# A change to a kernel

A Trainium2 kernel in raw Bass. Each change is traced through the code before it is run; then its result is given, and at the end why.

## The kernel

This version passes the check below.

~~~python
from contextlib import ExitStack
import concourse.bass as bass
from concourse import mybir
F32 = mybir.dt.float32
F32R = mybir.dt.float32r
I32 = mybir.dt.int32
ALU = mybir.AluOpType
ACT = mybir.ActivationFunctionType
AX_X = mybir.AxisListType.X
P = 128
FIELDS = 39
DIM = 16
BATCH = 1024
SIZE = 128
HALF = SIZE // 2
TILE = 512
SAMPLES = TILE // DIM
TILES = BATCH // SAMPLES
GROUPS = P // FIELDS
SLOTS = -(-FIELDS * SAMPLES // P)
FULL = FIELDS * SAMPLES // SLOTS
ROTATIONS = FIELDS // 2 + 1
C0 = -(-ROTATIONS // GROUPS)
C0_ROWS = [P] * C0
FRONT = FIELDS - C0
BACK = slice(GROUPS * FRONT, P)
BACK_ROWS = P - GROUPS * FRONT
AGAIN = -(-(FRONT + BACK_ROWS - FIELDS) * SAMPLES // SLOTS)
assert BACK_ROWS >= C0 - 1 + ROTATIONS and C0 * GROUPS >= ROTATIONS
C1 = -(-FIELDS // 2)
C1_ROWS = [P] * C1
QUARTER = P // 4
UNIT = 4
NATIVE, OWN, POOL, STACKED = range(4)
UNITS = {
    "0a": (OWN, 0, 3), "0b": (NATIVE, 3, C0),
    "1a": (NATIVE, 12, 16), "1b": (POOL, 0, 4), "1c": (OWN, 8, 12), "1d": (POOL, 4, 8),
    "1e": (NATIVE, 16, C1 - 1), "1s": (STACKED, C1 - 1, C1),
    "2a": (NATIVE, 12, 16), "2b": (POOL, 0, 4), "2c": (NATIVE, 8, 12), "2d": (POOL, 4, 8),
    "2e": (NATIVE, 16, C1 - 1), "2s": (STACKED, C1 - 1, C1),
}
SPLIT = [3, 12, 8]
SPREAD = {
    "p": (0, [[j, 4 + j, 8 + j, 12 + j] for j in range(4)]),
    "q": (4, [[16 + j, 20 + j, 24 + j, 28 + j] for j in range(4)]),
    "r": (8, [[32, 34, 36, 35], [33, 38, 37, 37]]),
}
SPREAD_CHUNKS = 10
READS = {
    "a": [("p", j, False) for j in range(4)], "b": [("q", j, False) for j in range(4)],
    "c": [("p", j, True) for j in range(4)], "d": [("q", j, True) for j in range(4)],
    "e": [("r", 0, False), ("r", 1, False), ("r", 0, True), ("r", 1, True)],
}
START, END = "start", "end"
FORMED = (["0a", "0b", "1a", "1b", "1c", "1d", "1e"],
          ["0a", "0b", "2b", "2a", "2c", "2d", "1a", "1b", "2e", "1c", "1d", "1e"],
          ["2b", "2a", "2d", "2c", "2e"])
HIGHS = (["0a", "1b", "1c", "1d", "1s"],
         ["0a", "2b", "2d", "1b", "2s", "1c", "1d", "1s"],
         ["2b", "2d", "2s"])
OWN_LOWS = (["0a", "1c", "1s"],
            ["0a", "2s", "1c", "1s"],
            ["2s"])
POOL_LOWS = (["1b", "1d"],
             ["2b", "2d", "1b", "1d"],
             ["2b", "2d"])
TAKEN = (["0b", "0a", "1a", "1b", "1c", "1e", "1d", "1s"],
         ["0b", "0a", "2a", "2c", "2b", "1a", "2d", "2e", "2s", "1b", "1c", "1e", "1d", "1s"],
         ["2a", "2c", "2b", "2d", "2e", "2s"])
RING = 4
POOL_RING = 2
def count(steps, t, unit=None, kinds=range(4), ago=0):
    start, turn, end = steps
    def of_kinds(units):
        return sum(UNITS[u][0] in kinds for u in units)
    def upto(units):
        return of_kinds(units[:units.index(unit) + 1]) if unit else 0
    if t is START:
        return upto(start)
    if t is END:
        return of_kinds(start) + of_kinds(turn) * (TILES - 1 - ago) + upto(turn if ago else end)
    return of_kinds(start) + upto(turn) - of_kinds(turn) * ago + t * of_kinds(turn)
def slot(t, unit):
    return (count(FORMED, t if t is START or t is END else 0, unit) - 1) % RING
assert len(FORMED[1]) % RING == 0
assert [UNITS[u][0] for u in FORMED[0][1 - RING:]] == [UNITS[u][0] for u in FORMED[1][1 - RING:]]
H1 = 512
H2 = 256
CTX = 16
TOP_LOADS = 11
WRITES = 3
M1 = H1 // P
M2 = H2 // P
BANK = 512
NH = BATCH // BANK
Z_COLS = (slice(0, BANK), slice(BANK, BATCH - SAMPLES), slice(BATCH - SAMPLES, BATCH))
def tower(nc, table, ids, offsets, ctx_t, w0a, w0b, w1, w2, b0, b1, b2, wt1, bt1, wt2, bt2, wt3, out):
    with ExitStack() as ctx:
        def sb(name, shape, dt=F32):
            return ctx.enter_context(nc.sbuf_tensor(name, shape, dt))
        def sem(name):
            return ctx.enter_context(nc.semaphore(name))
        x0_dram = nc.dram_tensor("x0_rows", [1 + TILES * 2 * FIELDS, TILE], F32, kind="Internal").ap()
        ids_sb = sb("ids_sb", [P, TILES * SLOTS], I32)
        offsets_sb = sb("offsets_sb", [P, SLOTS], I32)
        rows_sb = sb("rows_sb", [P, 2, SLOTS], I32)
        gathered = sb("gathered", [P, 2, SLOTS * DIM])
        x0_rep = sb("x0_rep", [P, TILE])
        prod = sb("prod", [P, RING, UNIT, TILE])
        own_hi = sb("own_hi", [P, UNIT, TILE], F32R)
        own_lo = sb("own_lo", [P, UNIT, TILE], F32R)
        pool_hi = sb("pool_hi", [P, POOL_RING, UNIT, TILE], F32R)
        pool_lo = sb("pool_lo", [P, POOL_RING, UNIT, TILE], F32R)
        stacked = sb("stacked", [P, TILE], F32R)
        direct01 = sb("direct01", [P, TILE])
        direct2 = sb("direct2", [P, TILE])
        w0_sb = sb("w0_sb", [P, C0, SIZE])
        w1_sb = sb("w1_sb", [P, C1 - 1 - SPLIT[1], SIZE])
        w2_sb = sb("w2_sb", [P, C1 - 1 - SPLIT[2], SIZE])
        w0_hi = sb("w0_hi", [P, SPLIT[0], SIZE], F32R)
        w0_lo = sb("w0_lo", [P, SPLIT[0], SIZE], F32R)
        w1_hi = sb("w1_hi", [P, SPLIT[1], SIZE], F32R)
        w1_lo = sb("w1_lo", [P, SPLIT[1], SIZE], F32R)
        w2_hi = sb("w2_hi", [P, SPLIT[2], SIZE], F32R)
        w2_lo = sb("w2_lo", [P, SPLIT[2], SIZE], F32R)
        ws_hi = sb("ws_hi", [P, 2, SIZE], F32R)
        ws_lo = sb("ws_lo", [HALF, 2, SIZE], F32R)
        b0_sb = sb("b0_sb", [P, 1])
        b1_sb = sb("b1_sb", [P, 1])
        b2_sb = sb("b2_sb", [P, 1])
        z = sb("z", [P, 2, BATCH])
        wt1_sb = sb("wt1_sb", [P, 2, H1])
        wt1c_sb = sb("wt1c_sb", [3 * CTX, H1])
        wt2_sb = sb("wt2_sb", [P, M1, H2])
        wt3_sb = sb("wt3_sb", [P, M2])
        bt1_sb = sb("bt1_sb", [P, M1])
        bt2_sb = sb("bt2_sb", [P, M2])
        def staged(slot, rows, chunks):
            return prod[0:rows, slot, :, :].rearrange("p u n -> p (u n)")[:, 0:chunks * SIZE].rearrange(
                "p (c s) -> p c s", s=SIZE)
        w1_staged, w2_staged, w0b_staged = staged(0, P, SPLIT[1]), staged(1, P, SPLIT[2]), staged(2, P, C0)
        ws_staged = staged(3, P, 2)
        with ExitStack() as passing:
            x0_rot = passing.enter_context(
                nc.sbuf_tensor("x0_rot", [P, C0, TILE], F32))
            x0_spread = passing.enter_context(
                nc.sbuf_tensor("x0_spread", [P, 2, SPREAD_CHUNKS, TILE], F32))
        z_hi = sb("z_hi", [P, 2, BATCH], F32R)
        ctx_parts = sb("ctx_parts", [3 * CTX, BATCH], F32R)
        wt1c_parts = sb("wt1c_parts", [3 * CTX, H1], F32R)
        h1_hi0 = sb("h1_hi0", [P, M1, BANK], F32R)
        h1 = sb("h1", [P, M1, BANK])
        ctx_sb = sb("ctx_sb", [3 * CTX, BATCH])
        h1_lo0 = sb("h1_lo0", [P, M1, BANK], F32R)
        h1_hi1 = sb("h1_hi1", [P, M1, BANK], F32R)
        h1_lo1 = sb("h1_lo1", [P, M1, BANK], F32R)
        h1_hi, h1_lo = (h1_hi0, h1_hi1), (h1_lo0, h1_lo1)
        own_hi_flat = own_hi[:, :, :].rearrange("p u n -> p (u n)")
        wt1_hi = own_hi_flat[:, 0:2 * H1].rearrange("p (c n) -> p c n", c=2)
        wt1_lo = own_hi_flat[:, 2 * H1:4 * H1].rearrange("p (c n) -> p c n", c=2)
        z_lo = own_lo[:, :, :].rearrange("p u n -> p (u n)").rearrange("p (c n) -> p c n", c=2)
        wt2_hi, wt2_lo = (x[:, 0, :, :].rearrange("p u n -> p (u n)")[:, 0:M1 * H2].rearrange(
            "p (c n) -> p c n", c=M1) for x in (pool_hi, pool_lo))
        wt1c_hi = x0_rep[0:3 * CTX, :].bitcast(F32R)
        h2 = prod[:, 1, :, :].rearrange("p (m h) n -> p m h n", h=NH)
        y = prod[0:1, 0, 0:NH, :]
        ps = ctx.enter_context(nc.psum_tensor("ps", [P, 8, BANK], F32))
        ps0, ps1, ps2 = (ps[:, i, :] for i in range(3))
        rep_ps = ps[:, 3, :]
        x1 = (ps[:, 4, :], ps[:, 6, :])
        x2 = (ps[:, 5, :], ps[:, 7, :])
        stacked_ps = ps[0:HALF, 7, :]
        BANKS1 = ((6, 0, 3, 4), (0, 1, 5, 2))
        BANKS2 = ((6, 7), (3, 4))
        BANKS3 = (6, 3)
        ids_loaded = sem("ids_loaded")
        rows_ready = sem("rows_ready")
        rows_seen = sem("rows_seen")
        tile_gathered = [sem("tile_gathered_" + half) for half in ("even", "odd")]
        x0_written = [sem("x0_written_" + half) for half in ("even", "odd")]
        rep_loaded = sem("rep_loaded")
        rep_ready = sem("rep_ready")
        rows_in_hbm = sem("rows_in_hbm")
        rot_loaded = {unit: sem("rot_loaded_" + unit) for unit in ("0a", "0b")}
        spread_loaded = {(letter, half): sem("spread_loaded_" + letter + ("_even", "_odd")[half])
                         for letter in SPREAD for half in range(2)}
        w0_loaded = sem("w0_loaded")
        w0b_loaded = sem("w0b_loaded")
        w0_ready = sem("w0_ready")
        w1_loaded = sem("w1_loaded")
        w2_loaded = sem("w2_loaded")
        ws_loaded = sem("ws_loaded")
        whi_ready = sem("whi_ready")
        wlo_ready = sem("wlo_ready")
        biases_loaded = sem("biases_loaded")
        top_loaded = sem("top_loaded")
        prod_ready = sem("prod_ready")
        half_ready = sem("half_ready")
        hi_ready = sem("hi_ready")
        stacked_hi_ready = sem("stacked_hi_ready")
        own_lo_ready = sem("own_lo_ready")
        pool_lo_ready = sem("pool_lo_ready")
        used = {NATIVE: sem("native_used"), OWN: sem("own_used"), POOL: sem("pool_used"),
                STACKED: sem("stacked_used")}
        x1_ready = sem("x1_ready")
        x1_swapped = sem("x1_swapped")
        x2_ready = sem("x2_ready")
        x2_swapped = sem("x2_swapped")
        direct0_ready = sem("direct0_ready")
        direct1_ready = sem("direct1_ready")
        direct2_ready = sem("direct2_ready")
        sum01_done = sem("sum01_done")
        sum2_done = sem("sum2_done")
        z_hi_ready = sem("z_hi_ready")
        z_lo_ready = sem("z_lo_ready")
        top_hi_ready = sem("top_hi_ready")
        top_lo_ready = sem("top_lo_ready")
        h1_done = sem("h1_done")
        h1_hi_ready = sem("h1_hi_ready")
        h1_lo_ready = sem("h1_lo_ready")
        h2_done = sem("h2_done")
        h2_ready = sem("h2_ready")
        y_done = sem("y_done")
        y_ready = sem("y_ready")
        out_written = sem("out_written")
        def x0_rows(t, first, pattern):
            return bass.AP(tensor=x0_dram.tensor, offset=t * (2 * FIELDS * TILE) + (TILE + first), ap=pattern)
        block = ctx.enter_context(nc.Block())
        @block.gpsimd
        def _(pool):
            def low_parts(t, unit):
                _, first, end = UNITS[unit]
                i = POOL_LOWS[0 if t is START else 1].index(unit) % POOL_RING
                pool.wait_ge(hi_ready, count(HIGHS, t, unit, (OWN, POOL)))
                nc.gpsimd.tensor_tensor(pool_lo[:, i, 0:end - first, :], prod[:, slot(t, unit), 0:end - first, :],
                                        pool_hi[:, i, 0:end - first, :].bitcast(F32), ALU.subtract
                                        ).then_inc(pool_lo_ready, 1)
            def look_up(tile, half):
                nc.gpsimd.tensor_tensor(rows_sb[:, half, :], ids_sb[:, bass.ds(tile * SLOTS, SLOTS)], offsets_sb[:],
                                        ALU.add).then_inc(rows_ready, 1)
            def gather(tile, half, first, end):
                if first == 0:
                    pool.wait_ge(rows_ready, tile + 1)
                    pool.sem_inc(rows_seen, 1)
                for j in range(first, end):
                    nc.gpsimd.indirect_dma_start(
                        gathered[:, half, DIM * j:DIM * (j + 1)], None, table[:, :],
                        bass.IndirectOffsetOnAxis(ap=rows_sb[:, half, j:j + 1], axis=0),
                    ).then_inc(tile_gathered[half], 16)
            def rows_free(tile, half):
                pool.wait_ge(x0_written[half], 8 * WRITES * (tile - half))
            EARLY, MIDWAY = 7, 9
            pool.wait_ge(ids_loaded, 32)
            for tile in range(2):
                look_up(tile, tile)
                gather(tile, tile, 0, SLOTS)
            rows_free(2, 0)
            look_up(2, 0)
            low_parts(START, "1b")
            gather(2, 0, 0, SLOTS)
            rows_free(3, 1)
            look_up(3, 1)
            low_parts(START, "1d")
            gather(3, 1, 0, EARLY)
            def turn(t, half):
                low_parts(t, "2b")
                gather(t + 3, 1 - half, EARLY, MIDWAY)
                low_parts(t, "2d")
                low_parts(t, "1b")
                gather(t + 3, 1 - half, MIDWAY, SLOTS)
                rows_free(t + 4, half)
                look_up(t + 4, half)
                low_parts(t, "1d")
                gather(t + 4, half, 0, EARLY)
            with pool.Fori(0, TILES - 5, 2) as t:
                for half in range(2):
                    turn(t + half, half)
            with pool.Fori(TILES - 4, TILES - 3) as t:
                low_parts(t, "2b")
                gather(t + 3, 1, EARLY, MIDWAY)
                low_parts(t, "2d")
                low_parts(t, "1b")
                gather(t + 3, 1, MIDWAY, SLOTS)
                low_parts(t, "1d")
            with pool.Fori(TILES - 3, TILES - 1) as t:
                for unit in POOL_LOWS[1]:
                    low_parts(t, unit)
            for unit in POOL_LOWS[2]:
                low_parts(END, unit)
        @block.sync
        def _(sp):
            sp.dma_start(ids_sb[:], ids).then_inc(ids_loaded, 16)
            sp.dma_start(offsets_sb[:], offsets).then_inc(ids_loaded, 16)
            sp.dma_start(w0_sb[:], w0a).then_inc(w0_loaded, 16)
            sp.dma_start(w0b_staged, w0b).then_inc(w0b_loaded, 16)
            for i, w, w_staged, w_sb, loaded in ((1, w1, w1_staged, w1_sb, w1_loaded),
                                                 (2, w2, w2_staged, w2_sb, w2_loaded)):
                whole = w[0:(C1 - 1) * P, :].rearrange("(c p) s -> p c s", p=P)
                sp.dma_start(w_staged, whole[:, 0:SPLIT[i], :]).then_inc(loaded, 16)
                sp.dma_start(w_sb[:, :, :], whole[:, SPLIT[i]:, :]).then_inc(loaded, 16)
                for g in range(2):
                    sp.dma_start(ws_staged[HALF * g:HALF * (g + 1), i - 1, :], w[(C1 - 1) * P:, :]
                                 ).then_inc(ws_loaded, 16)
            for b, b_sb in ((b0, b0_sb), (b1, b1_sb), (b2, b2_sb)):
                sp.dma_start(b_sb[:], b.rearrange("(s a) -> s a", a=1)).then_inc(biases_loaded, 16)
            def write_x0(tile, half):
                sp.wait_ge(tile_gathered[half], 8 * SLOTS * (tile - half + 2))
                n = SLOTS * DIM
                sp.dma_start(x0_rows(tile, 0, [[n, AGAIN], [FIELDS * TILE, 2], [1, n]]),
                             gathered[0:AGAIN, half, :].unsqueeze(1).to_broadcast([AGAIN, 2, n])
                             ).then_inc(x0_written[half], 16)
                sp.dma_start(x0_rows(tile, AGAIN * n, [[n, FULL - AGAIN], [1, n]]), gathered[AGAIN:FULL, half, :]
                             ).then_inc(x0_written[half], 16)
                rest = FIELDS * TILE - FULL * n
                sp.dma_start(x0_rows(tile, FULL * n, [[rest, 1], [1, rest]]), gathered[FULL:FULL + 1, half, 0:rest]
                             ).then_inc(x0_written[half], 16)
            def load_rotations(t):
                sp.dma_start(x0_rep[0:BACK.start, :], x0_rows(t, 0, [[TILE, FRONT], [0, GROUPS], [1, TILE]])
                             ).then_inc(rep_loaded, 16)
                sp.dma_start(x0_rep[BACK, :], x0_rows(t, FRONT * TILE, [[TILE, BACK_ROWS], [1, TILE]])
                             ).then_inc(rep_loaded, 16)
                for unit in ("0a", "0b"):
                    _, c, end = UNITS[unit]
                    n = (end - c) * TILE
                    sp.dma_start(x0_rot[0:BACK.start, c:end, :],
                                 x0_rows(t, c * TILE, [[TILE, FRONT], [C0 * TILE, GROUPS], [1, n]])
                                 ).then_inc(rot_loaded[unit], 16)
                    sp.dma_start(x0_rot[BACK, c:end, :], x0_rows(t, (FRONT + c) * TILE, [[0, BACK_ROWS], [1, n]])
                                 ).then_inc(rot_loaded[unit], 16)
            def load_spread(t, letter, half):
                first, fields = SPREAD[letter]
                for quarter in range(4):
                    rows = slice(QUARTER * quarter, QUARTER * (quarter + 1))
                    field, step = fields[0][quarter], fields[1][quarter] - fields[0][quarter]
                    sp.dma_start(x0_spread[rows, half, first:first + len(fields), :],
                                 x0_rows(t, field * TILE, [[0, QUARTER], [step * TILE, len(fields)], [1, TILE]])
                                 ).then_inc(spread_loaded[letter, half], 16)
            def reload_spread(t, letter, half):
                last_unit = {"p": "2c", "q": "2d", "r": "2e"}[letter]
                sp.wait_ge(prod_ready, count(FORMED, t, last_unit))
                load_spread(t + 2, letter, half)
            def reload_rotations(tile, half, turn):
                sp.wait_ge(x0_written[half], 8 * WRITES * (tile - half + 2))
                sp.sem_inc(rows_in_hbm, 1)
                sp.wait_ge(prod_ready, count(FORMED, turn, "0b"))
                load_rotations(tile)
            write_x0(0, 0)
            sp.wait_ge(x0_written[0], 16 * WRITES)
            load_rotations(0)
            for letter in SPREAD:
                load_spread(0, letter, 0)
            write_x0(1, 1)
            for i in range(3):
                sp.dma_start(wt1c_sb[CTX * i:CTX * (i + 1)], wt1[2 * P:, :]).then_inc(top_loaded, 16)
            for dst, src in ((wt1_sb[:], wt1[0:2 * P, :].rearrange("(c p) n -> p c n", p=P)),
                             (wt2_sb[:], wt2.rearrange("(c p) n -> p c n", p=P)),
                             (wt3_sb[:], wt3), (bt1_sb[:], bt1), (bt2_sb[:], bt2)):
                sp.dma_start(dst, src).then_inc(top_loaded, 16)
            reload_rotations(1, 1, START)
            sp.wait_ge(x0_written[1], 16 * WRITES)
            for letter in SPREAD:
                load_spread(1, letter, 1)
            write_x0(2, 0)
            def reload(t, half, write=True):
                reload_rotations(t + 2, half, t)
                for letter in SPREAD:
                    reload_spread(t, letter, half)
                if write:
                    write_x0(t + 3, 1 - half)
            with sp.Fori(0, TILES - 5, 2) as t:
                reload(t, 0)
                reload(t + 1, 1)
            reload(TILES - 4, 0)
            reload(TILES - 3, 1, write=False)
            sp.wait_ge(prod_ready, count(FORMED, TILES - 2, "2e"))
            for i in range(3):
                sp.dma_start(ctx_sb[CTX * i:CTX * (i + 1)], ctx_t).then_inc(top_loaded, 16)
            sp.wait_ge(y_ready, NH)
            sp.dma_start(out.rearrange("(h b) a -> a h b", h=NH), y).then_inc(out_written, 16)
            sp.wait_ge(out_written, 16)
        @block.vector
        def _(dve):
            dve.sem_inc(sum01_done, 1)
            dve.sem_inc(sum2_done, 1)
            dve.wait_ge(w0_loaded, 16)
            dve.wait_ge(w0b_loaded, 16)
            nc.vector.tensor_tensor(w0_sb[:], w0_sb[:], w0b_staged, ALU.add).then_inc(w0_ready, 1)
            for i, (w, w_hi, w_lo) in enumerate(((w0_sb[:, 0:SPLIT[0], :], w0_hi, w0_lo),
                                                 (w1_staged, w1_hi, w1_lo), (w2_staged, w2_hi, w2_lo),
                                                 (ws_staged[0:HALF], ws_hi[0:HALF], ws_lo))):
                dve.wait_ge(whi_ready, i + 1)
                nc.vector.tensor_tensor(w_lo[:], w, w_hi[:].bitcast(F32), ALU.subtract).then_inc(wlo_ready, 1)
            dve.wait_ge(wlo_ready, 4)
            def products(t, unit, chunk_rows, left, right, half=None):
                units = FORMED[0] if t is START else FORMED[1] + FORMED[2 if t is END else 1]
                place = len(units) - 1 - units[::-1].index(unit) - RING
                if place >= 0:
                    holder = units[place]
                    ago = int(t is not START and place < len(FORMED[1]))
                    if UNITS[holder][0] == NATIVE:
                        dve.wait_ge(used[NATIVE], count(TAKEN, t, holder, [NATIVE], ago))
                    elif UNITS[holder][0] == OWN:
                        dve.wait_ge(own_lo_ready, count(OWN_LOWS, t, holder, ago=ago))
                    else:
                        dve.wait_ge(pool_lo_ready, count(POOL_LOWS, t, holder, ago=ago))
                    if holder[1] == "e":
                        dve.wait_ge(own_lo_ready, count(OWN_LOWS, t, holder[0] + "s", ago=ago))
                _, first, end = UNITS[unit]
                end += unit[1] == "e"
                full = sum(chunk_rows[c] == chunk_rows[0] for c in range(first, end))
                parts = ((first, full), (first + full, end - first - full))
                if unit[1] == "e":
                    parts = ((first, UNIT // 2), (first + UNIT // 2, UNIT // 2))
                if half is not None:
                    parts = ((first + half * UNIT // 2, UNIT // 2),)
                for c, m in parts:
                    if m:
                        rows = chunk_rows[c]
                        last = nc.vector.tensor_tensor(prod[0:rows, slot(t, unit), c - first:c - first + m, :],
                                                       left(rows, c, m), right(rows, c, m), ALU.mult)
                last.then_inc(half_ready if half == 0 else prod_ready, 1)
            def low_parts(t, unit, rows=P):
                _, first, end = UNITS[unit]
                dve.wait_ge(hi_ready, count(HIGHS, t, unit, (OWN, POOL)))
                nc.vector.tensor_tensor(own_lo[0:rows, 0:end - first, :], prod[0:rows, slot(t, unit), 0:end - first, :],
                                        own_hi[0:rows, 0:end - first, :].bitcast(F32), ALU.subtract
                                        ).then_inc(own_lo_ready, 1)
            def stacked_low_parts(t, unit=None):
                i = slot(t, unit[0] + "e") if unit else slot(START, "1e")
                dve.wait_ge(stacked_hi_ready, 2 * count(HIGHS, t, unit, (STACKED,)))
                nc.vector.tensor_tensor(stacked[HALF:P, :], prod[0:HALF, i, UNIT - 1, :],
                                        stacked_ps, ALU.subtract).then_inc(own_lo_ready, 1)
            def same(x):
                return lambda rows, c, m: x[0:rows, :].unsqueeze(1).to_broadcast([rows, m, TILE])
            def chunks_of(x):
                return lambda rows, c, m: x[0:rows, c:c + m, :]
            def layer0(t, tile):
                dve.wait_ge(rep_ready, tile + 1)
                for unit in ("0a", "0b"):
                    dve.wait_ge(rot_loaded[unit], 32 * (tile + 1))
                    products(t, unit, C0_ROWS, chunks_of(x0_rot), same(rep_ps))
                    if unit == "0a" and t is not START:
                        stacked_low_parts(t)
                low_parts(t, "0a")
            def form(t, tile, place, unit, x, half=None):
                reads = READS[unit[1]]
                first = UNITS[unit][1]
                letter, _, swapped = reads[0]
                if x is x1 and not swapped:
                    dve.wait_ge(spread_loaded[letter, place], 32 * (tile - place + 2))
                def spread(rows, c, m):
                    c = SPREAD[letter][0] + reads[c - first][1]
                    return x0_spread[0:rows, place, c:c + m, :]
                def factor(rows, c, m):
                    return same(x[reads[c - first][2]])(rows, c, m)
                products(t, unit, C1_ROWS, spread, factor, half)
            def form_first(t, tile, place):
                form(t, tile, place, "2a", x2, half=0)
                form(t, tile, place, "2b", x2)
                form(t, tile, place, "2a", x2, half=1)
            def sum_dims(z_out, src):
                return nc.vector.tensor_reduce(z_out, src.rearrange("p (b d) -> p b d", d=DIM), AX_X, ALU.add)
            def sum01(t):
                dve.wait_ge(direct0_ready, t + 1)
                dve.wait_ge(direct1_ready, t + 1)
                sum_dims(z[:, 0, bass.ds(t * SAMPLES, SAMPLES)], direct01[:, :]).then_inc(sum01_done, 1)
            def sum2(t):
                dve.wait_ge(direct2_ready, t + 2)
                sum_dims(z[:, 1, bass.ds(t * SAMPLES, SAMPLES)], direct2[:, :]).then_inc(sum2_done, 1)
            layer0(START, 0)
            dve.wait_ge(x1_ready, 2)
            for unit in ("1a", "1b", "1c", "1d"):
                if unit == "1c":
                    dve.wait_ge(x1_swapped, 4)
                form(START, 0, 0, unit, x1)
            low_parts(START, "1c")
            form(START, 0, 0, "1e", x1)
            dve.wait_ge(pool_lo_ready, 1)
            def turn(t, half):
                layer0(t, t + 1)
                dve.wait_ge(x2_ready, 2 * (t + 1))
                form_first(t, t, half)
                dve.wait_ge(x2_swapped, 4 * (t + 1))
                form(t, t, half, "2c", x2)
                form(t, t, half, "2d", x2)
                sum01(t)
                dve.wait_ge(x1_ready, 2 * (t + 2))
                form(t, t + 1, 1 - half, "1a", x1)
                form(t, t + 1, 1 - half, "1b", x1)
                form(t, t, half, "2e", x2)
                dve.wait_ge(x1_swapped, 4 * (t + 2))
                form(t, t + 1, 1 - half, "1c", x1)
                stacked_low_parts(t, "2s")
                form(t, t + 1, 1 - half, "1d", x1)
                low_parts(t, "1c")
                form(t, t + 1, 1 - half, "1e", x1)
                sum2(t)
            with dve.Fori(0, TILES - 2, 2) as t:
                turn(t, 0)
                turn(t + 1, 1)
            with dve.Fori(TILES - 2, TILES - 1) as t:
                turn(t, 0)
            last = TILES - 1
            stacked_low_parts(END)
            def low(dst, src, hi):
                return nc.vector.tensor_tensor(dst, src, hi.bitcast(F32), ALU.subtract)
            def z_low_parts(i):
                cols = Z_COLS[i]
                dve.wait_ge(z_hi_ready, i + 1)
                low(z_lo[:, :, cols], z[:, :, cols], z_hi[:, :, cols]).then_inc(z_lo_ready, 1)
            dve.wait_ge(top_hi_ready, 1)
            low(wt1c_parts[0:2 * CTX, :], wt1c_sb[0:2 * CTX, :], wt1c_hi[0:2 * CTX, :]).then_inc(top_lo_ready, 1)
            dve.wait_ge(top_hi_ready, 2)
            rows = slice(2 * CTX, 3 * CTX)
            low(ctx_parts[rows, :], ctx_sb[rows, :], ctx_parts[rows, :]).then_inc(top_lo_ready, 1)
            dve.wait_ge(top_hi_ready, 5)
            low(wt1_lo, wt1_sb[:], wt1_hi).then_inc(top_lo_ready, 1)
            z_low_parts(0)
            dve.wait_ge(x2_ready, 2 * TILES)
            form_first(END, last, 1)
            dve.wait_ge(x2_swapped, 4 * TILES)
            for unit in ("2d", "2c", "2e"):
                form(END, last, 1, unit, x2)
            stacked_low_parts(END, "2s")
            sum01(last)
            def h1_low_parts(n):
                for m in range(M1):
                    dve.wait_ge(h1_hi_ready, 2 * (M1 * n + m + 1))
                    low(h1_lo[n][:, m, :], h1[:, m, :], h1_hi[n][:, m, :]).then_inc(h1_lo_ready, 1)
            h1_low_parts(0)
            dve.wait_ge(top_hi_ready, 6)
            low(wt2_lo, wt2_sb[:], wt2_hi).then_inc(top_lo_ready, 1)
            z_low_parts(1)
            sum2(last)
            z_low_parts(2)
            h1_low_parts(1)
            for n in range(NH):
                dve.wait_ge(y_done, n + 1)
                nc.vector.tensor_copy(y[:, n, :], ps[0:1, BANKS3[n], :]).then_inc(y_ready, 1)
        @block.tensor
        def _(pe):
            LAYERS = ((C0_ROWS, w0_sb, 0, w0_hi, w0_lo, ps0),
                      (C1_ROWS, w1_sb, SPLIT[1], w1_hi, w1_lo, ps1),
                      (C1_ROWS, w2_sb, SPLIT[2], w2_hi, w2_lo, ps2))
            def contract(t, unit):
                layer = int(unit[0])
                chunk_rows, w_native, native_first, w_hi, w_lo, out_ps = LAYERS[layer]
                of_layer = [u for u in TAKEN[0 if t is START else 2 if t is END else 1] if u[0] == unit[0]]
                start, stop = unit == of_layer[0], unit == of_layer[-1]
                kind, first, end = UNITS[unit]
                if unit == "2a":
                    pe.wait_ge(half_ready, TILES if t is END else t + 1)
                elif kind == NATIVE:
                    pe.wait_ge(prod_ready, count(FORMED, t, unit))
                elif kind == POOL:
                    pe.wait_ge(pool_lo_ready, count(POOL_LOWS, t, unit))
                else:
                    pe.wait_ge(own_lo_ready, count(OWN_LOWS, t, unit))
                if kind == STACKED:
                    nc.tensor.matmul(out_ps, ws_hi[:, layer - 1, :], stacked[:, :], start=start, stop=False)
                    mm = nc.tensor.matmul(out_ps, ws_lo[:, layer - 1, :], stacked[0:HALF, :], start=False, stop=stop)
                    mm.then_inc(used[STACKED], 1)
                    return
                i = (count(POOL_LOWS, t if t is START or t is END else 0, unit) - 1) % POOL_RING if kind == POOL else 0
                for c in range(first, end):
                    rows = slice(0, chunk_rows[c])
                    begin, finish = start and c == first, stop and c == end - 1
                    if unit == "2a" and c == first + UNIT // 2:
                        pe.wait_ge(prod_ready, count(FORMED, t, unit))
                    if kind == NATIVE:
                        mm = nc.tensor.matmul(out_ps, w_native[rows, c - native_first, :],
                                              prod[rows, slot(t, unit), c - first, :], start=begin, stop=finish)
                    else:
                        hi, lo = ((own_hi[rows, c - first, :], own_lo[rows, c - first, :]) if kind == OWN else
                                  (pool_hi[rows, i, c - first, :], pool_lo[rows, i, c - first, :]))
                        nc.tensor.matmul(out_ps, w_hi[rows, c, :], lo, start=begin, stop=False)
                        nc.tensor.matmul(out_ps, w_lo[rows, c, :], hi, start=False, stop=False)
                        mm = nc.tensor.matmul(out_ps, w_hi[rows, c, :], hi, start=False, stop=finish)
                mm.then_inc(used[kind], 1)
            pe.wait_ge(w0_ready, 1)
            pe.wait_ge(wlo_ready, 4)
            pe.wait_ge(w1_loaded, 32)
            pe.wait_ge(w2_loaded, 32)
            def keep_busy(n):
                for _ in range(n):
                    nc.tensor.matmul(ps2, w0_sb[:, 0, :], w0_sb[:, 0:TILE // SIZE, :].rearrange(
                        "p c s -> p (c s)"), start=True, stop=True)
            pe.wait_ge(x0_written[0], 16 * WRITES)
            keep_busy(9)
            for unit in TAKEN[0]:
                if unit == "1a":
                    keep_busy(4)
                elif unit == "1b":
                    keep_busy(5)
                contract(START, unit)
            with pe.Fori(0, TILES - 1) as t:
                for unit in TAKEN[1]:
                    if unit == "0b":
                        pe.wait_ge(direct0_ready, t + 1)
                    elif unit == "2a":
                        pe.wait_ge(direct2_ready, t + 1)
                    elif unit == "1a":
                        pe.wait_ge(direct1_ready, t + 1)
                    contract(t, unit)
            def mlp1(n):
                cols = slice(BANK * n, BANK * (n + 1))
                for m in range(M1):
                    outs = slice(P * m, P * (m + 1))
                    bank = ps[:, BANKS1[n][m], :]
                    for c in range(2):
                        nc.tensor.matmul(bank, wt1_hi[:, c, outs], z_lo[:, c, cols], start=(c == 0), stop=False)
                        nc.tensor.matmul(bank, wt1_lo[:, c, outs], z_hi[:, c, cols], start=False, stop=False)
                        nc.tensor.matmul(bank, wt1_hi[:, c, outs], z_hi[:, c, cols], start=False, stop=False)
                    nc.tensor.matmul(bank, wt1c_parts[:, outs], ctx_parts[:, cols],
                                     start=False, stop=True).then_inc(h1_done, 1)
            def mlp2(n):
                for m in range(M2):
                    outs = slice(P * m, P * (m + 1))
                    bank = ps[:, BANKS2[n][m], :]
                    for c in range(M1):
                        pe.wait_ge(h1_lo_ready, M1 * n + (M1 if n == 0 else c + 1))
                        nc.tensor.matmul(bank, wt2_hi[:, c, outs], h1_lo[n][:, c, :], start=(c == 0), stop=False)
                        nc.tensor.matmul(bank, wt2_lo[:, c, outs], h1_hi[n][:, c, :], start=False, stop=False)
                        mm = nc.tensor.matmul(bank, wt2_hi[:, c, outs], h1_hi[n][:, c, :],
                                              start=False, stop=(c == M1 - 1))
                    mm.then_inc(h2_done, 1)
            def mlp3(n):
                for c in range(M2):
                    pe.wait_ge(h2_ready, M2 * n + c + 1)
                    mm = nc.tensor.matmul(ps[0:1, BANKS3[n], :], wt3_sb[:, c:c + 1], h2[:, c, n, :],
                                          start=(c == 0), stop=(c == M2 - 1))
                mm.then_inc(y_done, 1)
            pe.wait_ge(z_lo_ready, 1)
            pe.wait_ge(top_lo_ready, 3)
            pe.wait_ge(top_hi_ready, 5)
            mlp1(0)
            pe.wait_ge(direct2_ready, TILES)
            for unit in TAKEN[2]:
                contract(END, unit)
            pe.wait_ge(top_lo_ready, 4)
            mlp2(0)
            pe.wait_ge(z_lo_ready, 3)
            mlp1(1)
            mlp3(0)
            mlp2(1)
            mlp3(1)
        @block.scalar
        def _(act):
            def relu(dst, src, bias):
                return nc.scalar.activation(dst, src, ACT.Relu, bias=bias)
            def copy(dst, src):
                return nc.scalar.activation(dst, src, ACT.Copy)
            LOW, HIGH = slice(0, HALF), slice(HALF, SIZE)
            def high_parts(t, unit, rows=P):
                kind, first, end = UNITS[unit]
                formed = unit[0] + "e" if kind == STACKED else unit
                act.wait_ge(prod_ready, count(FORMED, t, formed))
                ring = POOL_RING if kind == POOL else 1
                n = count(TAKEN, t if t is START or t is END else 0, unit, [kind])
                if n > ring:
                    act.wait_ge(used[kind], count(TAKEN, t, unit, [kind]) - ring)
                if kind == STACKED:
                    src = prod[:, slot(t, formed), UNIT - 1, :]
                    for dst in (stacked_ps.bitcast(F32R), stacked[0:HALF, :]):
                        copy(dst, src[0:HALF, :]).then_inc(stacked_hi_ready, 1)
                    return
                hi = own_hi if kind == OWN else pool_hi[:, (n - 1) % POOL_RING, :, :]
                dst, src = hi[0:rows, 0:end - first, :], prod[0:rows, slot(t, unit), 0:end - first, :]
                copy(dst, src).then_inc(hi_ready, 1)
            def copy_rep(tile):
                act.wait_ge(rep_loaded, 32 * (tile + 1))
                copy(rep_ps, x0_rep[:, :]).then_inc(rep_ready, 1)
            def next_factor(out_ps, bias, x, x_ready):
                for half in (LOW, HIGH):
                    relu(x[0][half, :], out_ps[LOW, :], bias[LOW, :]).then_inc(x_ready, 1)
            def swapped_factor(out_ps, bias, x, x_swapped):
                for quarter in range(4):
                    dst = slice(QUARTER * quarter, QUARTER * (quarter + 1))
                    src = slice(QUARTER, HALF) if quarter % 2 == 0 else slice(0, QUARTER)
                    relu(x[1][dst, :], out_ps[src, :], bias[src, :]).then_inc(x_swapped, 1)
            def direct_outputs(tile, out_ps, bias, direct, direct_ready):
                act.wait_ge(sum01_done, tile + 1)
                relu(direct, out_ps[HIGH, :], bias[HIGH, :]).then_inc(direct_ready, 1)
            def factor1(t):
                act.wait_ge(used[OWN], count(TAKEN, t, "0a", [OWN]))
                next_factor(ps0, b0_sb, x1, x1_ready)
            def factor1_swapped():
                swapped_factor(ps0, b0_sb, x1, x1_swapped)
            def direct0(tile):
                direct_outputs(tile, ps0, b0_sb, direct01[LOW, :], direct0_ready)
            def outputs1(t, tile):
                act.wait_ge(used[STACKED], count(TAKEN, t, None, [STACKED]))
                next_factor(ps1, b1_sb, x2, x2_ready)
                swapped_factor(ps1, b1_sb, x2, x2_swapped)
            def direct1(tile):
                direct_outputs(tile, ps1, b1_sb, direct01[HIGH, :], direct1_ready)
            def outputs2(t, tile):
                act.wait_ge(used[STACKED], count(TAKEN, t, "2s", [STACKED]))
                act.wait_ge(sum2_done, tile + 1)
                relu(direct2[:, :], ps2, b2_sb[:, :]).then_inc(direct2_ready, 1)
            act.sem_inc(direct2_ready, 1)
            act.wait_ge(w0_ready, 1)
            copy(w0_hi[:], w0_sb[:, 0:SPLIT[0], :]).then_inc(whi_ready, 1)
            act.wait_ge(w1_loaded, 32)
            copy(w1_hi[:], w1_staged).then_inc(whi_ready, 1)
            act.wait_ge(w2_loaded, 32)
            copy(w2_hi[:], w2_staged).then_inc(whi_ready, 1)
            act.wait_ge(ws_loaded, 64)
            copy(ws_hi[:], ws_staged).then_inc(whi_ready, 1)
            act.wait_ge(biases_loaded, 16 * 3)
            copy_rep(0)
            high_parts(START, "0a")
            factor1(START)
            factor1_swapped()
            direct0(0)
            high_parts(START, "1b")
            high_parts(START, "1c")
            high_parts(START, "1d")
            copy_rep(1)
            high_parts(START, "1s")
            def turn(t, last=False):
                high_parts(t, "0a")
                outputs1(t, t)
                high_parts(t, "2b")
                direct1(t)
                factor1(t)
                high_parts(t, "2d")
                factor1_swapped()
                direct0(t + 1)
                high_parts(t, "1b")
                high_parts(t, "2s")
                high_parts(t, "1c")
                high_parts(t, "1d")
                outputs2(t, t)
                if not last:
                    copy_rep(t + 2)
                high_parts(t, "1s")
            with act.Fori(0, TILES - 2) as t:
                turn(t)
            turn(TILES - 2, last=True)
            act.wait_ge(top_loaded, 16 * TOP_LOADS)
            copy(wt1c_hi, wt1c_sb[:]).then_inc(top_hi_ready, 1)
            copy(ctx_parts[:, :], ctx_sb[:]).then_inc(top_hi_ready, 1)
            act.wait_ge(top_lo_ready, 1)
            for rows in (slice(0, CTX), slice(2 * CTX, 3 * CTX)):
                copy(wt1c_parts[rows, :], wt1c_hi[rows, :].bitcast(F32)).then_inc(top_hi_ready, 1)
            act.wait_ge(used[OWN], count(TAKEN, END, None, [OWN]))
            copy(wt1_hi, wt1_sb[:]).then_inc(top_hi_ready, 1)
            def z_high_parts(cols):
                copy(z_hi[:, :, cols], z[:, :, cols]).then_inc(z_hi_ready, 1)
            act.wait_ge(sum01_done, TILES)
            act.wait_ge(sum2_done, TILES)
            z_high_parts(Z_COLS[0])
            def h1_outputs(n, m):
                act.wait_ge(h1_done, M1 * n + m + 1)
                if n:
                    act.wait_ge(h1_lo_ready, M1)
                for dst in (h1, h1_hi[n]):
                    relu(dst[:, m, :], ps[:, BANKS1[n][m], :], bt1_sb[:, m:m + 1]).then_inc(h1_hi_ready, 1)
            def h2_outputs(n):
                for m in range(M2):
                    act.wait_ge(h2_done, M2 * n + m + 1)
                    relu(h2[:, m, n, :], ps[:, BANKS2[n][m], :], bt2_sb[:, m:m + 1]).then_inc(h2_ready, 1)
            outputs1(END, TILES - 1)
            direct1(TILES - 1)
            z_high_parts(Z_COLS[1])
            high_parts(END, "2b")
            h1_outputs(0, 0)
            high_parts(END, "2d")
            h1_outputs(0, 1)
            h1_outputs(0, 2)
            high_parts(END, "2s")
            h1_outputs(0, 3)
            act.wait_ge(used[POOL], count(TAKEN, END, "2b", [POOL]))
            copy(wt2_hi, wt2_sb[:]).then_inc(top_hi_ready, 1)
            outputs2(END, TILES - 1)
            act.wait_ge(sum01_done, TILES + 1)
            act.wait_ge(sum2_done, TILES + 1)
            z_high_parts(Z_COLS[2])
            h2_outputs(0)
            for m in range(M1):
                h1_outputs(1, m)
            h2_outputs(1)
def kernel(**inputs):
    import numpy as np
    import concourse.bacc as bacc
    from concourse.bass_utils import run_bass_kernel_spmd
    a = {k: np.asarray(v) for k, v in inputs.items()}
    tables = [a[f"tbl_{f}"] for f in range(FIELDS)]
    starts = np.cumsum([0] + [t.shape[0] for t in tables[:-1]]).astype(np.int32)
    place = np.minimum(np.arange(P * SLOTS), FIELDS * SAMPLES - 1)
    ids = a["ids"].reshape(TILES, SAMPLES, FIELDS).transpose(0, 2, 1).reshape(TILES, FIELDS * SAMPLES)
    ids = ids[:, place].reshape(TILES, P, SLOTS).transpose(1, 0, 2).reshape(P, TILES * SLOTS)
    offsets = starts[place // SAMPLES].reshape(P, SLOTS)
    w0 = a["L0_rec_w0"]
    w0a = np.zeros((P, C0, SIZE), np.float32)
    w0b = np.zeros((P, C0, SIZE), np.float32)
    for i in range(FIELDS):
        for r in range(ROTATIONS):
            k = (i + r) % FIELDS
            p, c = (GROUPS * i + r // C0, r % C0) if i < FRONT else (BACK.start + i - FRONT + r, i - FRONT)
            w0a[p, c] = w0[i, k]
            if r:
                w0b[p, c] = w0[k, i]
    def paired(w, layer):
        def rows(letter, chunk, swapped):
            return np.concatenate([w[field, QUARTER * h:QUARTER * (h + 1)] for field, h in
                                   zip(SPREAD[letter][1][chunk], (1, 0, 1, 0) if swapped else (0, 1, 0, 1))])
        chunks = {first + n: rows(*read) for u, (kind, first, end) in UNITS.items()
                  if u[0] == layer and kind != STACKED
                  for n, read in enumerate(READS[u[1]][0:end - first])}
        return np.concatenate([chunks[c] for c in range(C1 - 1)] + [rows(*READS["e"][-1])[0:HALF]])
    host = {
        "table": np.concatenate(tables, axis=0),
        "ids": ids, "offsets": offsets,
        "ctx_t": a["dense_ctx"].T,
        "w0a": w0a, "w0b": w0b,
        "w1": paired(a["L0_rec_w1"].reshape(FIELDS, HALF, SIZE), "1"),
        "w2": paired(a["L0_rec_w2"].reshape(FIELDS, HALF, SIZE), "2"),
        "b0": a["L0_rec_b0"], "b1": a["L0_rec_b1"], "b2": a["L0_rec_b2"],
        "wt1": a["W_top1"], "bt1": a["b_top1"].reshape(M1, P).T,
        "wt2": a["W_top2"], "bt2": a["b_top2"].reshape(M2, P).T,
        "wt3": a["W_top3"].reshape(M2, P).T,
    }
    host = {k_: np.ascontiguousarray(v) for k_, v in host.items()}
    nc = bacc.Bacc("TRN2", target_bir_lowering=False, num_devices=1)
    args = [nc.dram_tensor(k_, v.shape, mybir.dt.from_np(v.dtype), kind="ExternalInput").ap() for k_, v in host.items()]
    args.append(nc.dram_tensor("out", (BATCH, 1), F32, kind="ExternalOutput").ap())
    tower(nc, *args)
    result = run_bass_kernel_spmd(nc, [host], core_ids=[0])
    return result.results[0]["out"]
~~~

## The check

Each version is built for the chip and then run in the instruction-level simulator with its race detector on. The run must end, and the outputs must be finite and agree with the reference within bounds. A version can fail by a data race, a semaphore race, a deadlock, NaN or inf, wrong values, a read of memory that it has not written, or a refusal by the build. The simulator fills memory that was never written with NaN and refuses most reads of bytes that still belong to an earlier tile.

## Change 1, to the kernel above

~~~diff
--- before.py
+++ after.py
@@ -64,7 +64,7 @@
 POOL_LOWS = (["1b", "1d"],
              ["2b", "2d", "1b", "1d"],
              ["2b", "2d"])
-TAKEN = (["0b", "0a", "1a", "1b", "1c", "1e", "1d", "1s"],
+TAKEN = (["0a", "0b", "1a", "1b", "1c", "1e", "1d", "1s"],
          ["0b", "0a", "2a", "2c", "2b", "1a", "2d", "2e", "2s", "1b", "1c", "1e", "1d", "1s"],
          ["2a", "2c", "2b", "2d", "2e", "2s"])
 RING = 4
@@ -124,7 +124,7 @@
         w2_hi = sb("w2_hi", [P, SPLIT[2], SIZE], F32R)
         w2_lo = sb("w2_lo", [P, SPLIT[2], SIZE], F32R)
         ws_hi = sb("ws_hi", [P, 2, SIZE], F32R)
-        ws_lo = sb("ws_lo", [HALF, 2, SIZE], F32R)
+        ws_lo = sb("ws_lo", [P, 2, SIZE], F32R)
         b0_sb = sb("b0_sb", [P, 1])
         b1_sb = sb("b1_sb", [P, 1])
         b2_sb = sb("b2_sb", [P, 1])
@@ -146,8 +146,8 @@
             x0_spread = passing.enter_context(
                 nc.sbuf_tensor("x0_spread", [P, 2, SPREAD_CHUNKS, TILE], F32))
         z_hi = sb("z_hi", [P, 2, BATCH], F32R)
-        ctx_parts = sb("ctx_parts", [3 * CTX, BATCH], F32R)
-        wt1c_parts = sb("wt1c_parts", [3 * CTX, H1], F32R)
+        ctx_parts = sb("ctx_parts", [P, BATCH], F32R)
+        wt1c_parts = sb("wt1c_parts", [P, H1], F32R)
         h1_hi0 = sb("h1_hi0", [P, M1, BANK], F32R)
         h1 = sb("h1", [P, M1, BANK])
         ctx_sb = sb("ctx_sb", [3 * CTX, BATCH])
@@ -213,6 +213,7 @@
         sum2_done = sem("sum2_done")
         z_hi_ready = sem("z_hi_ready")
         z_lo_ready = sem("z_lo_ready")
+        top_zeroed = sem("top_zeroed")
         top_hi_ready = sem("top_hi_ready")
         top_lo_ready = sem("top_lo_ready")
         h1_done = sem("h1_done")
@@ -250,17 +251,19 @@
             def rows_free(tile, half):
                 pool.wait_ge(x0_written[half], 8 * WRITES * (tile - half))
             EARLY, MIDWAY = 7, 9
+            nc.gpsimd.memset(ctx_parts[:, :].bitcast(F32), 0.0).then_inc(top_zeroed, 1)
+            nc.gpsimd.memset(wt1c_parts[:, :].bitcast(F32), 0.0).then_inc(top_zeroed, 1)
             pool.wait_ge(ids_loaded, 32)
             for tile in range(2):
                 look_up(tile, tile)
                 gather(tile, tile, 0, SLOTS)
             rows_free(2, 0)
             look_up(2, 0)
+            gather(2, 0, 0, SLOTS)
             low_parts(START, "1b")
-            gather(2, 0, 0, SLOTS)
+            low_parts(START, "1d")
             rows_free(3, 1)
             look_up(3, 1)
-            low_parts(START, "1d")
             gather(3, 1, 0, EARLY)
             def turn(t, half):
                 low_parts(t, "2b")
@@ -385,12 +388,13 @@
             dve.wait_ge(w0_loaded, 16)
             dve.wait_ge(w0b_loaded, 16)
             nc.vector.tensor_tensor(w0_sb[:], w0_sb[:], w0b_staged, ALU.add).then_inc(w0_ready, 1)
-            for i, (w, w_hi, w_lo) in enumerate(((w0_sb[:, 0:SPLIT[0], :], w0_hi, w0_lo),
-                                                 (w1_staged, w1_hi, w1_lo), (w2_staged, w2_hi, w2_lo),
-                                                 (ws_staged[0:HALF], ws_hi[0:HALF], ws_lo))):
+            for i, (w, w_hi, w_lo) in enumerate(((w0_sb[:, 0:SPLIT[0], :], w0_hi[:], w0_lo[:]),
+                                                 (w1_staged, w1_hi[:], w1_lo[:]), (w2_staged, w2_hi[:], w2_lo[:]),
+                                                 (ws_staged[0:HALF], ws_hi[0:HALF], ws_lo[0:HALF]))):
                 dve.wait_ge(whi_ready, i + 1)
-                nc.vector.tensor_tensor(w_lo[:], w, w_hi[:].bitcast(F32), ALU.subtract).then_inc(wlo_ready, 1)
-            dve.wait_ge(wlo_ready, 4)
+                nc.vector.tensor_tensor(w_lo, w, w_hi.bitcast(F32), ALU.subtract).then_inc(wlo_ready, 1)
+            nc.vector.memset(ws_lo[HALF:P].bitcast(F32), 0.0).then_inc(wlo_ready, 1)
+            dve.wait_ge(wlo_ready, 5)
             def products(t, unit, chunk_rows, left, right, half=None):
                 units = FORMED[0] if t is START else FORMED[1] + FORMED[2 if t is END else 1]
                 place = len(units) - 1 - units[::-1].index(unit) - RING
@@ -439,9 +443,12 @@
                 for unit in ("0a", "0b"):
                     dve.wait_ge(rot_loaded[unit], 32 * (tile + 1))
                     products(t, unit, C0_ROWS, chunks_of(x0_rot), same(rep_ps))
-                    if unit == "0a" and t is not START:
+                    if unit == "0a" and t is START:
+                        low_parts(t, "0a")
+                    elif unit == "0a":
                         stacked_low_parts(t)
-                low_parts(t, "0a")
+                if t is not START:
+                    low_parts(t, "0a")
             def form(t, tile, place, unit, x, half=None):
                 reads = READS[unit[1]]
                 first = UNITS[unit][1]
@@ -558,7 +565,7 @@
                     pe.wait_ge(own_lo_ready, count(OWN_LOWS, t, unit))
                 if kind == STACKED:
                     nc.tensor.matmul(out_ps, ws_hi[:, layer - 1, :], stacked[:, :], start=start, stop=False)
-                    mm = nc.tensor.matmul(out_ps, ws_lo[:, layer - 1, :], stacked[0:HALF, :], start=False, stop=stop)
+                    mm = nc.tensor.matmul(out_ps, ws_lo[:, layer - 1, :], stacked[:, :], start=False, stop=stop)
                     mm.then_inc(used[STACKED], 1)
                     return
                 i = (count(POOL_LOWS, t if t is START or t is END else 0, unit) - 1) % POOL_RING if kind == POOL else 0
@@ -578,7 +585,7 @@
                         mm = nc.tensor.matmul(out_ps, w_hi[rows, c, :], hi, start=False, stop=finish)
                 mm.then_inc(used[kind], 1)
             pe.wait_ge(w0_ready, 1)
-            pe.wait_ge(wlo_ready, 4)
+            pe.wait_ge(wlo_ready, 5)
             pe.wait_ge(w1_loaded, 32)
             pe.wait_ge(w2_loaded, 32)
             def keep_busy(n):
@@ -586,7 +593,7 @@
                     nc.tensor.matmul(ps2, w0_sb[:, 0, :], w0_sb[:, 0:TILE // SIZE, :].rearrange(
                         "p c s -> p (c s)"), start=True, stop=True)
             pe.wait_ge(x0_written[0], 16 * WRITES)
-            keep_busy(9)
+            keep_busy(10)
             for unit in TAKEN[0]:
                 if unit == "1a":
                     keep_busy(4)
@@ -682,7 +689,10 @@
                 act.wait_ge(sum01_done, tile + 1)
                 relu(direct, out_ps[HIGH, :], bias[HIGH, :]).then_inc(direct_ready, 1)
             def factor1(t):
-                act.wait_ge(used[OWN], count(TAKEN, t, "0a", [OWN]))
+                if t is START:
+                    act.wait_ge(used[NATIVE], count(TAKEN, t, "0b", [NATIVE]))
+                else:
+                    act.wait_ge(used[OWN], count(TAKEN, t, "0a", [OWN]))
                 next_factor(ps0, b0_sb, x1, x1_ready)
             def factor1_swapped():
                 swapped_factor(ps0, b0_sb, x1, x1_swapped)
@@ -739,8 +749,9 @@
                 turn(t)
             turn(TILES - 2, last=True)
             act.wait_ge(top_loaded, 16 * TOP_LOADS)
+            act.wait_ge(top_zeroed, 2)
             copy(wt1c_hi, wt1c_sb[:]).then_inc(top_hi_ready, 1)
-            copy(ctx_parts[:, :], ctx_sb[:]).then_inc(top_hi_ready, 1)
+            copy(ctx_parts[0:3 * CTX, :], ctx_sb[:]).then_inc(top_hi_ready, 1)
             act.wait_ge(top_lo_ready, 1)
             for rows in (slice(0, CTX), slice(2 * CTX, 3 * CTX)):
                 copy(wt1c_parts[rows, :], wt1c_hi[rows, :].bitcast(F32)).then_inc(top_hi_ready, 1)
~~~

### Trace

1. The diff, in order.
 - `TAKEN[0]` starts 0a, 0b instead of 0b, 0a: the PE order for `ps0` at the start.
 - `ws_lo` grows from 64 to 128 partitions; `ctx_parts` and `wt1c_parts` grow from 48 to 128.
 - New semaphore `top_zeroed`; two Pool memsets of `ctx_parts` and `wt1c_parts` at kernel start.
 - Pool prologue: `gather(2, 0, 0, SLOTS)` goes before `low_parts(START, "1b")`; `low_parts(START, "1d")` goes before `rows_free(3, 1)`.
 - DVE: explicit views in the weight loop, a memset of `ws_lo[HALF:P]`, and `wlo_ready` now reaches 5.
 - `layer0` at START does `low_parts` for 0a before forming 0b.
 - The stacked low matmul uses all 128 rows of `ws_lo` and `stacked`; PE waits `wlo_ready` 5; `keep_busy(10)`.
 - `factor1(START)` waits `used[NATIVE]`; ACT waits `top_zeroed` 2 and writes only rows 0 to 47 of `ctx_parts`.

2. Does the new PE order keep the `ps0` group whole? `start, stop = unit == of_layer[0], unit == of_layer[-1]` gives 0a the start and 0b the stop. 0a has chunks 0 to 2, 0b chunks 3 to 6. `count(TAKEN, START, "0b", [NATIVE])` is 1, and the first increment of `used[NATIVE]` is 0b's last matmul. The Trainium skill states that MATMULs start and complete in program order, so 0a is also in `ps0` by then. `factor1(START)` is closed by that wait. Later turns keep 0b, 0a and the OWN wait, with unchanged per-kind totals.

3. Can the early 0a low part stall the start? DVE forms 0a (`prod_ready` 1), then `low_parts` waits `hi_ready` 1. ACT's `high_parts(START, "0a")` needs only `prod_ready` 1, and its ring test has n = 1. DVE then forms 0b and PE takes both. The next OWN unit, 1c, has its high copy gated by `used[OWN]` 1, and its low part waits for that copy. No cycle: `OWN_LOWS[0]` still begins with 0a.

4. Pool prologue. `look_up(2, 0)` makes `rows_ready` 3 and `gather(2, 0, ...)` waits 3; `rows_free(2, 0)` is 8*3*2 = 48 on `x0_written[0]`, met by `write_x0(0, 0)`. `low_parts` for 1b and 1d needs ACT's copies, which need DVE forming 1b and 1d from tile 0. 1d takes the slot of 0b (`used[NATIVE]` 1). Nothing there needs gather 3. `write_x0(3, 1)` waits for gathers that finish in turn 0, after both low parts. Progress holds.

5. `ws_lo`. Rows 0 to 63 are written by the subtract, rows 64 to 127 by the DVE memset on 64 partitions starting at 64. Both increments are included in 5, waited by DVE and PE. `stacked[HALF:P]` is written by `stacked_low_parts` before `own_lo_ready`, and the preceding high matmul already reads all 128 rows. Zero weights times finite values add nothing. Rows added to the tensors cost no bytes per partition.

6. Who owns the bytes of `ctx_parts` and `wt1c_parts` between the memset and mlp1? `x0_rot` and `x0_spread` are entered in `with ExitStack() as passing`, which closes before `z_hi` is allocated. FIELDS = 39 gives ROTATIONS 20, GROUPS 3, C0 = 7. `x0_rot` has 7*2048 = 14336 bytes per partition. After release, `z_hi` takes 8192, `ctx_parts` 4096, `wt1c_parts` 2048: 14336 in all, exactly the released `x0_rot`. The next ones agree with this layout: `h1_hi0` 8192 + `h1` 8192 + `ctx_sb` 4096 = 20480, one half of `x0_spread`. So `ctx_parts` lies on `x0_rot` chunks 4 and 5, and `wt1c_parts` on chunk 6.

7. Do the zeros survive? `load_rotations(0)` follows, with unit 0b covering `c:end` = 3:7. FRONT = 32, so BACK starts at 96: one DMA writes `x0_rot[0:96, 3:7, :]`, the other `x0_rot[96:128, 3:7, :]`. All 128 partitions of chunks 4 to 6 are overwritten with embedding rows. This repeats for every tile; the last is `reload(TILES - 3, 1, write=False)`, t = 29, loading tile 31. Afterwards the printed code writes only `ctx_parts[0:3 * CTX, :]`, and rows 0 to 47 of `wt1c_parts` (0 to 31 by DVE, then 0 to 15 and 32 to 47 by ACT). Rows 48 to 127 of both keep tile 31's rotations. The wait on `top_zeroed` has been satisfied since the start and says nothing about these bytes.

8. Are they read? `nc.tensor.matmul(bank, wt1c_parts[:, outs], ctx_parts[:, cols], ...)` is not in the diff. Formerly `[:]` meant 48 rows; now it means 128. Each of the h1 sums gains 80 products of embedding values by embedding values, on both n and all four m. They are finite and written, so neither NaN nor a never-written read arises. Their sum then goes through ReLU, wt2 and wt3 to `y`. The size of the embeddings is not printed, so the size of the error is not exactly known.

9. Could the early memset race with the DMA first? The memsets precede `look_up(0, 0)` on Pool. Each Q7 core runs its share in order, and `rows_ready` rises only when all eight cores finish the look-up. That gates the gather, then `tile_gathered`, `write_x0`, `x0_written` and `load_rotations(0)`. The chain orders memset before DMA, though wrongly for its purpose. The later end is also ordered: DVE waits `rot_loaded["0b"]`, and PE reaches mlp1 only after `z_lo_ready` and `top_lo_ready` from DVE. No race is seen.

10. Is a memset through an F32 view of an F32R tensor legal for an F32R matmul operand? Memset on Pool and DVE into SBUF is an ordinary operation; the Trainium skill does not say how a builder treats the source of F32R operands. This remains a small uncertainty.

11. Weighing: start order, prologue order and `ws_lo` all close on their waits. The zeroing is certain on every schedule to be undone by the rotation loads, and rows 48 to 127 then enter every first-layer top sum. The forecast is finite but wrong outputs; the remaining doubt is a builder refusal of the F32 memset views, or embeddings too small to breach the bounds.

Verdict before the run: it gives wrong values (chance of passing: 6 in 100).

### Result

The version read memory that it had not written, or went out of bounds.

~~~text
RuntimeError: Attempt to read data for sbuf tensor wt1c_parts (id: 44) accessed memory that's potentially conflicting with
  - x0_rot (line 144, 
~~~

## Trying a fix

Steps 6 and 7 found it: `wt1c_parts` in the message lies on chunk 6 of `x0_rot` (line 144; the message is cut there), whose loads undo the early memset. Rows 48 to 127, read by mlp1, need zeroing after the last 0b; `ctx_parts` likewise.

~~~diff
--- before.py
+++ after.py
@@ -252,6 +252,4 @@
                 pool.wait_ge(x0_written[half], 8 * WRITES * (tile - half))
             EARLY, MIDWAY = 7, 9
-            nc.gpsimd.memset(ctx_parts[:, :].bitcast(F32), 0.0).then_inc(top_zeroed, 1)
-            nc.gpsimd.memset(wt1c_parts[:, :].bitcast(F32), 0.0).then_inc(top_zeroed, 1)
             pool.wait_ge(ids_loaded, 32)
             for tile in range(2):
@@ -289,4 +287,7 @@
                 for unit in POOL_LOWS[1]:
                     low_parts(t, unit)
+            pool.wait_ge(prod_ready, count(FORMED, TILES - 2, "0b"))
+            nc.gpsimd.memset(ctx_parts[:, :].bitcast(F32), 0.0).then_inc(top_zeroed, 1)
+            nc.gpsimd.memset(wt1c_parts[:, :].bitcast(F32), 0.0).then_inc(top_zeroed, 1)
             for unit in POOL_LOWS[2]:
                 low_parts(END, unit)
~~~

The wait for 7 + 30 * 12 + 2 = 369 products puts both memsets after DVE's last read of `x0_rot`. ACT's existing wait for `top_zeroed` 2 puts them before every top-weight part, so PE reads zeros in rows 48 to 127. Pool gets there without needing END work, so no cycle arises. The remaining risk is a fault that the first message hid, such as one in the moved prologue; it looks small. Chance of passing: 88 in 100.

The patched version passed the check.

The run confirms that the late memsets satisfy the check; it was not run on a chip. This cures the fault and keeps the 128-row operands. Given up is the zeroing during the start: both memsets now precede Pool's END low parts. The new wait on `prod_ready` was not tested alone.

## Why change 1 failed

The deciding rule is the check's: it "refuses most reads of bytes that still belong to an earlier tile". Before the change the same matmul was protected by the shape `3 * CTX`: all its rows were rewritten after the last rotation load.

A chip would be harmed (not run): by the code, leftover embedding products enter each h1 sum; how far the output moves is not known.

The trace in hindsight. Step 8 went wrong, and step 11 followed it. Step 8 said "They are finite and written, so neither NaN nor a never-written read arises". It assumed that any written bytes may be read under any name. The check prints a second condition, bytes that still belong to an earlier tile. Applied to step 7's own result, it gives a refused read at the first `mlp1` matmul that reads `wt1c_parts`, before any output could be compared.

Step 11 also left that rule out of its remaining doubts. The forecast of wrong values fits what a chip would compute from the code, not what this simulator reports first. Steps 6 and 7, which decide the case, hold, and the patched version, which moves only the memsets and adds a wait, bears them out.

To carry over. When an operand is widened over bytes shared with a released buffer and zero-filled, check that the fill comes after the last write and the last read under the old name. If a later write under the old name covers the fill and nothing rewrites those bytes under the new name, this check refuses most reads of them before values are compared.
